# Post-cross-attention layer norm finished on GpSimd, and the last context chunk transposed between the two output-projection groups

A Trainium2 kernel in raw Bass, reviewed for correctness before it was run.

## The reference

~~~python
import numpy as np
import jax
import jax.numpy as jnp
def _softmax(x, axis=-1):
    return jax.nn.softmax(x, axis=axis)
def _gelu(x):
    return jax.nn.gelu(x, approximate=True)
def _silu(x):
    return jax.nn.silu(x)
def _sigmoid(x):
    return jax.nn.sigmoid(x)
def _layernorm(x, axis=-1, eps=1e-05):
    m = jnp.mean(x, axis=axis, keepdims=True)
    v = jnp.var(x, axis=axis, keepdims=True)
    return (x - m) / jnp.sqrt(v + eps)
def _scatter_add(tgt, idx, src, axis=0):
    return tgt.at[idx].add(src)
def _segment_sum(src, seg, n):
    return jax.ops.segment_sum(src, seg, n)
kernel_name = 'mk_decoder_postln_d1_seqx_r8_0b9aef'
def setup_inputs(seed: int=0):
    np.random.seed(seed)
    _w = jnp.asarray
    def _rec_inputs():
        import jax
        import jax.numpy as jnp
        _rk = jax.random.key(seed)
        x = 7.22e-05 + 1 * jax.random.normal(jax.random.fold_in(_rk, 1), (16, 256, 128), jnp.float32)
        _lenS = 256 - jax.random.randint(jax.random.fold_in(_rk, 7), (16,), 0, max(1, 256 // 4) + 1, jnp.int32)
        _lenS2 = 1601 - jax.random.randint(jax.random.fold_in(_rk, 8), (16,), 0, max(1, 1601 // 4) + 1, jnp.int32)
        _ctx_1024P = jax.random.normal(jax.random.fold_in(_rk, 11), (16, 16, 128), jnp.float32)
        _ctx_1024c = jax.random.dirichlet(jax.random.fold_in(_rk, 511), 0.3 * jnp.ones((16,), jnp.float32), (16, 1601))
        _ctx_1024t = jnp.einsum('bsk,bkd->bsd', _ctx_1024c, _ctx_1024P)
        _ctx_1024t = _ctx_1024t * jax.lax.rsqrt(jnp.mean(jnp.square(_ctx_1024t)) + 1e-12) * 0.953939
        ctx_1024 = 4.13588e-05 + 0.999923 * (_ctx_1024t + 0.3 * jax.random.normal(jax.random.fold_in(_rk, 611), (16, 1601, 128), jnp.float32))
        return (x, ctx_1024)
    x, ctx_1024 = _rec_inputs()
    def _L0_attn_setup():
        import jax, jax.numpy as jnp
        import numpy as np
        D_MODEL = 128
        def bitlinear(x, weight):
            scale = jnp.clip(jnp.mean(jnp.abs(weight), axis=1, keepdims=True), 1e-05, None)
            w_q = jnp.clip(jnp.round(weight / scale), -1.0, 1.0)
            w = weight + jax.lax.stop_gradient(w_q * scale - weight)
            return x @ w.T
        def rmsnorm(x, w, eps=1e-06):
            return x * jax.lax.rsqrt(jnp.mean(x * x, axis=-1, keepdims=True) + eps) * w
        key = jax.random.key(seed)
        ks = jax.random.split(key, 6)
        D = D_MODEL
        std = np.sqrt(2.0 / D)
        return {'x': jax.random.normal(ks[0], (4, 512, D), dtype=jnp.float32), 'Wr': jax.random.normal(ks[1], (D, D), dtype=jnp.float32) * std, 'Wk': jax.random.normal(ks[2], (D, D), dtype=jnp.float32) * std, 'Wv': jax.random.normal(ks[3], (D, D), dtype=jnp.float32) * std, 'Wo': jax.random.normal(ks[4], (D, D), dtype=jnp.float32) * std, 'decay': jnp.ones((D,), dtype=jnp.float32) * 0.99, 'ln_w': jnp.ones((D,), dtype=jnp.float32)}
    _L0_attn_all = _L0_attn_setup()
    _L0_attn_in = {k: v for k, v in _L0_attn_all.items() if k in ('Wr', 'Wk', 'Wv', 'Wo', 'decay', 'ln_w')}
    del _L0_attn_all
    def _L0_xattn_setup():
        import jax, jax.numpy as jnp
        import numpy as np
        B, LQ, LK = (4, 256, 256)
        DIM = 128
        H, D = (16, 64)
        AD = H * D
        SCALE = 1.0 / np.sqrt(D).astype(np.float32)
        key = jax.random.key(seed)
        ks = jax.random.split(key, 12)
        init = lambda k, shape, fan_in: jax.random.normal(k, shape, jnp.float32) / np.sqrt(fan_in).astype(np.float32)
        return {'x': jax.random.normal(ks[0], (B, LQ, DIM), jnp.float32), 'embeds': jax.random.normal(ks[1], (B, LK, DIM), jnp.float32), 'Wq': init(ks[2], (DIM, AD), DIM), 'bq': jnp.zeros((AD,), jnp.float32), 'Wk': init(ks[3], (DIM, AD), DIM), 'bk': jnp.zeros((AD,), jnp.float32), 'Wv': init(ks[4], (DIM, AD), DIM), 'bv': jnp.zeros((AD,), jnp.float32), 'Wo': init(ks[5], (AD, DIM), AD), 'bo': jnp.zeros((DIM,), jnp.float32)}
    _L0_xattn_all = _L0_xattn_setup()
    _L0_xattn_in = {k: v for k, v in _L0_xattn_all.items() if k in ('Wq', 'bq', 'Wk', 'bk', 'Wv', 'bv', 'Wo', 'bo')}
    del _L0_xattn_all
    def _L0_ffn_setup():
        import math
        import jax, jax.numpy as jnp
        import numpy as np
        B, S, D, F, E = (8, 256, 128, 512, 8)
        CAPACITY_FACTOR = 1.0
        key = jax.random.key(seed)
        k1, k2, k3, k4 = jax.random.split(key, 4)
        x = jax.random.normal(k1, (B, S, D), dtype=jnp.float32)
        Wr = jax.random.normal(k2, (D, E), dtype=jnp.float32) * (1.0 / math.sqrt(D))
        W1 = jax.random.normal(k3, (E, D, F), dtype=jnp.float32) * (1.0 / math.sqrt(D))
        W2 = jax.random.normal(k4, (E, F, D), dtype=jnp.float32) * (1.0 / math.sqrt(F))
        return {'x': x, 'Wr': Wr, 'W1': W1, 'W2': W2}
    _L0_ffn_all = _L0_ffn_setup()
    _L0_ffn_in = {k: v for k, v in _L0_ffn_all.items() if k in ('Wr', 'W1', 'W2')}
    del _L0_ffn_all
    return {'x': x, 'ctx_1024': ctx_1024, 'L0_attn_Wr': _L0_attn_in['Wr'], 'L0_attn_Wk': _L0_attn_in['Wk'], 'L0_attn_Wv': _L0_attn_in['Wv'], 'L0_attn_Wo': _L0_attn_in['Wo'], 'L0_attn_decay': _L0_attn_in['decay'], 'L0_attn_ln_w': _L0_attn_in['ln_w'], 'L0_xattn_Wq': _L0_xattn_in['Wq'], 'L0_xattn_bq': _L0_xattn_in['bq'], 'L0_xattn_Wk': _L0_xattn_in['Wk'], 'L0_xattn_bk': _L0_xattn_in['bk'], 'L0_xattn_Wv': _L0_xattn_in['Wv'], 'L0_xattn_bv': _L0_xattn_in['bv'], 'L0_xattn_Wo': _L0_xattn_in['Wo'], 'L0_xattn_bo': _L0_xattn_in['bo'], 'L0_ffn_Wr': _L0_ffn_in['Wr'], 'L0_ffn_W1': _L0_ffn_in['W1'], 'L0_ffn_W2': _L0_ffn_in['W2']}
def reference(x, ctx_1024, L0_attn_Wr, L0_attn_Wk, L0_attn_Wv, L0_attn_Wo, L0_attn_decay, L0_attn_ln_w, L0_xattn_Wq, L0_xattn_bq, L0_xattn_Wk, L0_xattn_bk, L0_xattn_Wv, L0_xattn_bv, L0_xattn_Wo, L0_xattn_bo, L0_ffn_Wr, L0_ffn_W1, L0_ffn_W2):
    import jax
    import jax.numpy as jnp
    def _L0_attn_ref(x, Wr, Wk, Wv, Wo, decay, ln_w):
        import jax, jax.numpy as jnp
        import numpy as np
        D_MODEL = 128
        def bitlinear(x, weight):
            scale = jnp.clip(jnp.mean(jnp.abs(weight), axis=1, keepdims=True), 1e-05, None)
            w_q = jnp.clip(jnp.round(weight / scale), -1.0, 1.0)
            w = weight + jax.lax.stop_gradient(w_q * scale - weight)
            return x @ w.T
        def rmsnorm(x, w, eps=1e-06):
            return x * jax.lax.rsqrt(jnp.mean(x * x, axis=-1, keepdims=True) + eps) * w
        B, T, D = x.shape
        r = jax.nn.sigmoid(bitlinear(x, Wr))
        k = bitlinear(x, Wk)
        v = bitlinear(x, Wv)
        dec = jax.nn.sigmoid(decay)
        kv = k * v
        positions = jnp.arange(T, dtype=x.dtype)
        log_decay = jnp.log(jnp.clip(dec, 1e-07, None))
        scale = jnp.exp(positions[:, None] * log_decay[None, :])
        scaled = kv / jnp.clip(scale, 1e-10, None)[None]
        cum = jnp.cumsum(scaled, axis=1)
        state = cum * scale[None]
        return bitlinear(rmsnorm(r * state, ln_w), Wo)
    def _L0_xattn_ref(x, embeds, Wq, bq, Wk, bk, Wv, bv, Wo, bo):
        import jax, jax.numpy as jnp
        import numpy as np
        B, LQ, LK = (4, 256, 256)
        DIM = 128
        H, D = (16, 64)
        AD = H * D
        SCALE = 1.0 / np.sqrt(D).astype(np.float32)
        b, lq, _ = x.shape
        lk = embeds.shape[1]
        q = (x @ Wq + bq).reshape(b, lq, H, D)
        k = (embeds @ Wk + bk).reshape(b, lk, H, D)
        v = (embeds @ Wv + bv).reshape(b, lk, H, D)
        scores = jnp.einsum('bqhd,bkhd->bhqk', q, k) * SCALE
        attn = jax.nn.softmax(scores, axis=-1)
        ctx = jnp.einsum('bhqk,bkhd->bqhd', attn, v).reshape(b, lq, AD)
        return ctx @ Wo + bo
    def _L0_ffn_ref(x, Wr, W1, W2):
        import math
        import jax, jax.numpy as jnp
        import numpy as np
        B, S, D, F, E = (8, 256, 128, 512, 8)
        CAPACITY_FACTOR = 1.0
        b, s, d = x.shape
        t = b * s
        cap = max(math.ceil(t * CAPACITY_FACTOR / E), 1)
        xf = x.reshape(t, d)
        probs = jax.nn.softmax(xf.astype(jnp.float32) @ Wr, axis=-1)
        eidx = jnp.argmax(probs, axis=-1)
        p_tok = jnp.take_along_axis(probs, eidx[:, None], axis=1)[:, 0]
        onehot = jax.nn.one_hot(eidx, E, dtype=jnp.int32)
        rank_all = jnp.cumsum(onehot, axis=0) - onehot
        rank = jnp.take_along_axis(rank_all, eidx[:, None], axis=1)[:, 0]
        keep = rank < cap
        slot = jnp.where(keep, rank, cap)
        dispatch = jnp.zeros((E, cap + 1), dtype=jnp.int32).at[eidx, slot].set(jnp.arange(t, dtype=jnp.int32))
        valid = jnp.zeros((E, cap + 1), dtype=bool).at[eidx, slot].set(keep)
        dispatch = dispatch[:, :cap]
        valid = valid[:, :cap]
        xe = xf[dispatch]
        h = jnp.maximum(jnp.einsum('ecd,edf->ecf', xe, W1), 0.0)
        ye = jnp.einsum('ecf,efd->ecd', h, W2)
        pe = p_tok[dispatch]
        ye = ye * (pe * valid.astype(ye.dtype))[:, :, None]
        y = jnp.zeros((t, d), dtype=x.dtype).at[dispatch.reshape(-1)].add(ye.reshape(E * cap, d).astype(x.dtype))
        return y.reshape(b, s, d)
    x = _layernorm(x + _L0_attn_ref(x, L0_attn_Wr, L0_attn_Wk, L0_attn_Wv, L0_attn_Wo, L0_attn_decay, L0_attn_ln_w), axis=-1)
    x = _layernorm(x + _L0_xattn_ref(x, ctx_1024, L0_xattn_Wq, L0_xattn_bq, L0_xattn_Wk, L0_xattn_bk, L0_xattn_Wv, L0_xattn_bv, L0_xattn_Wo, L0_xattn_bo), axis=-1)
    x = _layernorm(x + _L0_ffn_ref(x, L0_ffn_Wr, L0_ffn_W1, L0_ffn_W2), axis=-1)
    return x
_drawn_inputs = setup_inputs
def setup_inputs(seed=0):
    import zlib
    import numpy as np
    out = dict(_drawn_inputs(seed))
    spreads = {'L0_attn_decay': (0.9900000095367432, 0.2),
     'L0_attn_ln_w': (1.0, 0.2),
     'L0_xattn_bq': (0.0, 0.1),
     'L0_xattn_bk': (0.0, 0.1),
     'L0_xattn_bv': (0.0, 0.1),
     'L0_xattn_bo': (0.0, 0.1)}
    factors = {}
    for name, (base, spread) in spreads.items():
        noise = np.random.default_rng([zlib.crc32(name.encode()), seed]).standard_normal(out[name].shape)
        drawn = base * np.exp(spread * noise) if base else spread * noise
        out[name] = jnp.asarray(drawn.astype(out[name].dtype))
    for name, factor in factors.items():
        out[name] = (out[name] * factor).astype(out[name].dtype)
    return out
~~~

## The kernel before

This version passed the check below.

Parts that the change does not touch are left out, as marked.

~~~python
from contextlib import ExitStack
import concourse.bass as bass
from concourse import mybir
P = 128
F32 = mybir.dt.float32
F32R = mybir.dt.float32r
I32 = mybir.dt.int32
ALU = mybir.AluOpType
ACT = mybir.ActivationFunctionType
AX = mybir.AxisListType
HELD = 1
HELD_EXP = 4
class Chain:
    def __init__(self, eng, sem):
        self.eng, self.sem, self.base, self.steps = eng, sem, 0, 0
    def __call__(self, instruction):
        instruction.then_inc(self.sem, 1)
        self.steps += 1
        self.eng.wait_ge(self.sem, self.base + self.steps)
    def enter(self, turn, per_turn):
        self.start = self.base + self.steps
        self.base, self.steps, self.per_turn = self.start + turn * per_turn, 0, per_turn
# ... lines 23 to 25 left out
def decoder_layer(nc, x, ctx, Wr, Wk, Wv, Wo, decay, ln_w, xWq, xbq, xWk, xbk, xWv, xbv, xWo, xbo,
                  fWr, fW1, fW2, out):
    B, T, D = x.shape
    KEYS = ctx.shape[1]
    AD = xWq.shape[1]
    DH = 64
    H = AD // DH
    NJ = H // 2
    QT = T // P
    KT = -(-KEYS // P)
    KREM = KEYS - (KT - 1) * P
    NT = B * QT
    E = fWr.shape[1]
    F = fW1.shape[2]
    FC = F // P
    CAP = max(-(-B * T // E), 1)
    ST = CAP // P
    SLOTS = E * CAP
    AB = B // 2
    ATILES = 2 * QT
    AN = 2 * T
    SCALE = DH ** -0.5
    NG = NT // 4
    assert D == P and QT == 2 and H == 16 and CAP % P == 0 and B % 2 == 0 and ATILES == 4
    CH = (KEYS - 1) // 4
    assert 4 * CH + 1 == KEYS and CH % 2 == 0
    KEY0 = [0, CH, 2 * CH, 3 * CH]
    WID = [CH, CH, CH + 2, CH + 2]
    KPAD = KEYS + 1
    PART = [0, CH, 2 * CH, 3 * CH + 1, KEYS]
    xe_dram = nc.dram_tensor("slots_in", [SLOTS, D], F32, kind="Internal").ap()
    ye_dram = nc.dram_tensor("slots_out", [SLOTS + 1, D], F32, kind="Internal").ap()
    with ExitStack() as stack:
        def sb(name, shape, dt=F32):
            return stack.enter_context(nc.sbuf_tensor(name, shape, dt))
        def sem(name):
            return stack.enter_context(nc.semaphore(name))
        ps = stack.enter_context(nc.psum_tensor("ps", [P, 8, 512], F32))
# ... lines 64 to 107 left out
        xs = sb("xs", [P, 4, P])
        hrow = sb("hrow", [P, 4, P])
        x1s = sb("x1s", [P, 4, P])
        x1Ts = sb("x1Ts", [P, AN])
        ms = sb("ms", [P, 4])
        rms = sb("rms", [P, 4])
        stats = sb("stats", [P, 4, 6])
        mv = sb("mv", [P, 4, 2])
        ve = sb("ve", [P, 4])
        rstd = sb("rstd", [P, 4])
        pad = sb("pad", [P, 1])
        ctx_raw = sb("ctx_raw", [P, KT, P])
# ... lines 120 to 124 left out
        qb_cur = sb("qb_cur", [P, 2])
        q_f = sb("q_f", [P, 2, T])
        q_hi = sb("q_hi", [P, 2, T], F32R)
        q_lo = sb("q_lo", [P, 2, T], F32R)
        r_cur = sb("r_cur", [P, 1, 2 * QT])
        prob = sb("prob", [P, 2, KT * P])
        v_pair = sb("v_pair", [P, KT, P])
        mx = sb("mx", [P, 2, 4])
        nmx = sb("nmx", [P, 2])
        nbias = sb("nbias", [P, 2])
        esum = sb("esum", [P, 4, 4])
        den = sb("den", [P, 4])
        rden = sb("rden", [P, 4])
        rspread = sb("rspread", [P, QT, P])
        rdT = sb("rdT", [P, QT, P])
        heads_T = sb("heads_T", [P, NJ, T])
        logit = sb("logit", [P, NT, E])
        lm = sb("lm", [P, NT, E])
        ex = sb("ex", [P, NT, E])
        one_hot = sb("one_hot", [P, NT, E])
        rk = sb("rk", [P, NT, E])
        tot = sb("tot", [P, E, NT])
        cmask = sb("cmask", [P, E, NT])
        csum = sb("csum", [P, E, NT])
        tmax = sb("tmax", [P, NT])
        tden = sb("tden", [P, NT])
        ptok = sb("ptok", [P, NT])
        vmin = sb("vmin", [P, NT])
        rank = sb("rank", [P, NT])
        keep = sb("keep", [P, NT])
        slot = sb("slot", [P, NT])
# ... lines 156 to 191 left out
        a_x1 = sem("a_x1")
        a_x1_kept = sem("a_x1_kept")
        a_x1T_ps = sem("a_x1T_ps")
        a_x1T = sem("a_x1T")
        a_x1T_kept = sem("a_x1T_kept")
        a_r_ps = sem("a_r_ps")
        a_r = sem("a_r")
        ctx_in = sem("ctx_in")
        ctx_tr = sem("ctx_tr")
        ctx_hi_ok = sem("ctx_hi_ok")
# ... lines 202 to 207 left out
        q_hi_ok = sem("q_hi_ok")
        q_lo_ok = sem("q_lo_ok")
        scores = sem("scores")
        row_max = sem("row_max")
        exp_ok = sem("exp_ok")
        ring_full = sem("ring_full")
        ring_act = sem("ring_act")
        ring_dve = sem("ring_dve")
        rden_ok = sem("rden_ok")
        pv_ok = sem("pv_ok")
        rdT_ok = sem("rdT_ok")
        norm_ok = sem("norm_ok")
        y_ps = sem("y_ps")
        y_read = sem("y_read")
        b_var = sem("b_var")
        b_pow = sem("b_pow")
        x2_ok = sem("x2_ok")
        c_staged = sem("c_staged")
        c_tr = sem("c_tr")
        c_xT = sem("c_xT")
        c_logit = sem("c_logit")
        c_logit_kept = sem("c_logit_kept")
        c_lm = sem("c_lm")
        c_exp = sem("c_exp")
        c_hot = sem("c_hot")
        c_rank_ps = sem("c_rank_ps")
        c_dest = sem("c_dest")
        c_scatter = sem("c_scatter")
        f_in = [sem(f"f_in{i}") for i in range(2)]
        f_tr = sem("f_tr")
        f_xT = sem("f_xT")
# ... lines 239 to 248 left out
        RING = (4, 5, 7)
        NRB = len(RING)
        K_CHUNKS = [list(range(4 * c, min(4 * c + 4, KT))) for c in range(-(-KT // 4))]
        NC = len(K_CHUNKS)
        assert NC == 4
        CHUNKS = ([("v", 0, c) for c in range(NC)] + [("q", 0, 0)] +
                  [("t", u, c) for u in range(4) for c in range(NC)])
        NRING = len(CHUNKS)
        assert NRING % NRB == 0
        AT = {key: i for i, key in enumerate(CHUNKS)}
        BY_ACT = {("v", 0): 1, ("t", 0): 1, ("t", 1): 3, ("t", 2): 2, ("t", 3): 2}
        OWNER = ["query" if kind == "q" else "act" if c < BY_ACT[kind, u] else "dve" for kind, u, c in CHUNKS]
        RING_ACT = OWNER.count("act")
        RING_DVE = OWNER.count("dve")
        RING_FULL = RING_ACT + RING_DVE
        def filled(i):
            return i + 1 - OWNER[:i + 1].count("query")
        QBANK = RING[AT[("q", 0, 0)] % NRB]
        def emptied(i):
            return OWNER[:i + 1].count("act"), OWNER[:i + 1].count("dve")
        C_IN = ctx.rearrange("b k d -> (b k) d")
        block = stack.enter_context(nc.Block())
        @block.sync
        def _(sp):
# ... lines 273 to 298 left out
            def load_context(b):
                sp.dma_start(ctx_raw[:, 0:KT - 1, :], C_IN[bass.ds(b * KEYS, (KT - 1) * P)].rearrange(
                    "(t p) d -> p t d", p=P)).then_inc(ctx_in, 16)
                sp.dma_start(ctx_raw[0:KREM, KT - 1, :],
                             C_IN[bass.ds(b * KEYS + (KT - 1) * P, KREM)]).then_inc(ctx_in, 16)
            load_context(0)
            with sp.Fori(1, B) as b:
                sp.wait_ge(ctx_tr, b * NC + HELD)
                load_context(b)
            sp.wait_ge(ctx_tr, B * NC + HELD)
            load_context(0)
            sp.wait_ge(c_scatter, 16 * NT)
            with sp.Fori(0, E // 2) as i:
                for s in range(2):
                    sp.wait_ge(f_y, i * 2 + HELD)
                    sp.dma_start(xe[:, s, :, :], xe_dram[bass.ds(i * (2 * CAP) + s * CAP, CAP)].rearrange(
                        "(t p) d -> p t d", p=P)).then_inc(f_in[s], 16)
                    sp.dma_start(w1_sb[:, s, :], fW1[bass.ds(i * 2 + s, 1)].rearrange(
                        "o d f -> (o d) f")).then_inc(f_in[s], 16)
                    sp.dma_start(w2_sb[:, s, :, :], fW2[bass.ds(i * 2 + s, 1)].rearrange(
                        "o (c p) d -> p (o c) d", p=P)).then_inc(f_in[s], 16)
                for s in range(2):
                    sp.wait_ge(f_y_sb, i * 2 + s + 1 + HELD)
                    sp.dma_start(ye_dram[bass.ds(i * (2 * CAP) + s * CAP, CAP)].rearrange(
                        "(t p) d -> p t d", p=P), ye[:, s, :, :]).then_inc(f_out, 16)
            with sp.Fori(0, NG) as g:
                sp.wait_ge(g_ready, g + 1)
                sp.dma_start(out[bass.ds(g * 2, 2)].rearrange("b (t p) d -> p (b t) d", p=P),
                             x1s[:, :, :]).then_inc(g_out, 16)
            sp.wait_ge(g_out, 16 * NG + HELD)
        @block.gpsimd
        def _(pool):
            for held in (a_x1_kept,):
                pool.sem_inc(held, HELD)
            own = Chain(pool, pool_own)
            nc.gpsimd.memset(zeros[:, :], 0.0).then_inc(consts_ready, 1)
            own(nc.gpsimd.memset(ident[:, :], 0.0))
            nc.gpsimd.affine_select(out=ident[:, :], in_=ident[:, :], compare_op=ALU.not_equal, fill=1.0,
                                    base=0, pattern=[[-1, P]], channel_multiplier=1).then_inc(masks_ready, 1)
            own(nc.gpsimd.memset(tri[:, :], 0.0))
            nc.gpsimd.affine_select(out=tri[:, :], in_=tri[:, :], compare_op=ALU.is_ge, fill=1.0,
                                    base=0, pattern=[[-1, P]], channel_multiplier=1).then_inc(masks_ready, 1)
            nc.gpsimd.memset(ones[:, :], 1.0).then_inc(masks_ready, 1)
            nc.gpsimd.memset(minus_half[:, :], -0.5).then_inc(masks_ready, 1)
            nc.gpsimd.iota(iota8[:, :, :], pattern=[[0, NT], [1, E]], base=0, channel_multiplier=0,
                           allow_small_or_imprecise_dtypes=True).then_inc(masks_ready, 1)
            own(nc.gpsimd.memset(v_pair[:, KT - 1, :], 0.0))
            own(nc.gpsimd.memset(prob[:, 0, :], 0.0))
            nc.gpsimd.memset(prob[:, 1, :], 0.0).then_inc(masks_ready, 1)
            pool.wait_ge(masks_ready, 4)
            def power(dst, src, ready, count, done):
                pool.wait_ge(ready, count)
                nc.gpsimd.tensor_tensor(dst, src, minus_half[:, 0:src.shape[-1]], ALU.pow).then_inc(done, 1)
            with pool.Fori(0, AB) as i:
                power(rms[:, :], ms[:, :], a_var, i * 2 + 1, a_pow)
                power(rstd[:, :], ve[:, :], a_var, i * 2 + 2, a_pow)
                pool.wait_ge(a_x1, i + 1)
                nc.gpsimd.tensor_copy(x_all[:, bass.ds(i * 4, 4), :], x1s[:, :, :]).then_inc(a_x1_kept, 1)
            def stage_tokens(b):
                pool.wait_ge(q_ps, b * NJ + HELD)
                nc.gpsimd.tensor_copy(x1T_cur[:, :], x1T_all[:, bass.ds(b * T, T)]).then_inc(x1T_staged, 1)
            def stage_pair(pair, j):
                pool.wait_ge(consts_ready, 1)
                pool.wait_ge(q_ps, pair + HELD)
                pool.wait_ge(q_f_ok, pair + HELD)
                nc.gpsimd.tensor_copy(m_cur[:, :, :], m_tab[:, bass.ds(j * 2, 2), :]).then_inc(m_staged, 1)
                nc.gpsimd.tensor_copy(qb_cur[:, :], qb_tab[:, bass.ds(j * 2, 2)]).then_inc(m_staged, 1)
            pool.wait_ge(a_x1T_kept, AB + HELD)
            stage_tokens(0)
            with pool.Fori(0, NJ) as j:
                stage_pair(j, j)
            with pool.Fori(1, B) as b:
                stage_tokens(b)
                stage_pair(b * NJ, 0)
                power(rstd[:, 0:QT], ve[:, 0:QT], b_var, b, b_pow)
                with pool.Fori(1, NJ) as j:
                    stage_pair(b * NJ + j, j)
            stage_pair(B * NJ, 0)
            power(rstd[:, 0:QT], ve[:, 0:QT], b_var, B, b_pow)
            with pool.Fori(0, NG) as g:
                pool.wait_ge(x2_ok, B)
                pool.wait_ge(c_tr, g + HELD)
                nc.gpsimd.tensor_copy(hrow[:, :, :], x_all[:, bass.ds(g * 4, 4), :]).then_inc(c_staged, 1)
            pool.wait_ge(slots_zeroed, 16 * (SLOTS // P + 1))
            pool.wait_ge(c_dest, 1)
            for t in range(NT):
                nc.gpsimd.indirect_dma_start(
                    xe_dram[:, :], bass.IndirectOffsetOnAxis(ap=dest[:, t:t + 1], axis=0), x_all[:, t, :], None,
                    bounds_check=SLOTS - 1, oob_is_err=False).then_inc(c_scatter, 16)
            pool.wait_ge(f_out, 16 * E + HELD)
            for t in range(NT):
                nc.gpsimd.indirect_dma_start(
                    y_all[:, t, :], None, ye_dram[:, :], bass.IndirectOffsetOnAxis(ap=dest[:, t:t + 1], axis=0),
                    bounds_check=SLOTS, oob_is_err=False).then_inc(c_gather, 16)
            with pool.Fori(0, NG) as g:
                power(rstd[:, :], ve[:, :], g_var, g + 1, g_pow)
        @block.scalar
        def _(act):
            for held in (q_f_ok, a_x1T_kept, ring_act, f_relu,):
                act.sem_inc(held, HELD)
            act.sem_inc(exp_ok, HELD_EXP)
            copy = nc.scalar.copy
# ... lines 401 to 409 left out
            with act.Fori(0, AB) as i:
# ... lines 411 to 419 left out
                copy(x1Ts[:, :], ps[:, 6, :]).then_inc(a_x1T, 1)
                copy(x1T_all[:, bass.ds(i * AN, AN)], ps[:, 6, :]).then_inc(a_x1T_kept, 1)
            def query_out(n_pairs):
                act.wait_ge(q_ps, n_pairs + HELD)
# ... lines 424 to 431 left out
            query_high(1)
            def context_high(n_batches):
                for c, tiles in enumerate(K_CHUNKS):
                    n = sum(P if k < KT - 1 else KREM for k in tiles)
                    k0 = tiles[0] * P
                    act.wait_ge(ctx_tr, n_batches * NC + c + 1 + HELD)
                    copy(ctx_hi[:, k0:k0 + n], ps[:, RING[c % NRB], 0:n]).then_inc(ctx_hi_ok, 1)
                    copy(ctx_f[:, k0:k0 + n], ps[:, RING[c % NRB], 0:n]).then_inc(ctx_f_ok, 1)
            context_high(0)
            with act.Fori(0, B) as b:
                with act.Fori(0, NJ) as j:
                    pair = b * NJ + j
                    def ring(key):
# ... lines 445 to 454 left out
                        else:
                            copy(prob_T[:, u % 2, tiles[0]:tiles[-1] + 1, u // 2 * P:u // 2 * P + P],
                                 src[:, 0:len(tiles), :]).then_inc(ring_act, 1)
                    def exps(u):
                        act.wait_ge(row_max, pair * 4 + u + 1)
                        bias = nbias[:, u % 2:u % 2 + 1]
                        for c in range(4):
                            nc.scalar.activation(prob[:, u % 2, PART[c]:PART[c + 1]],
                                                 ps[:, c, PART[c] - KEY0[c]:PART[c + 1] - KEY0[c]], ACT.Exp,
                                                 bias=bias, accum_out=esum[:, u, c:c + 1]).then_inc(exp_ok, 1)
                    def spread(qt):
                        act.wait_ge(pv_ok, pair * 2 + qt + 1)
                        copy(rdT[:, qt, :], ps[:, 6, 2 * qt * P + P:2 * qt * P + 2 * P]).then_inc(rdT_ok, 1)
                    ring(("v", 0, 0))
                    exps(0)
# ... lines 470 to 501 left out
        def _(dve):
# ... lines 503 to 549 left out
            dve.wait_ge(setup_mm, 2)
            v.tensor_scalar(qb_tab[:, :], ps[:, 5, 0:H], SCALE, None, ALU.mult).then_inc(tables_dve, 1)
            v.tensor_scalar(kb_tab[:, :], ps[:, 5, H:2 * H], SCALE, None, ALU.mult).then_inc(tables_dve, 1)
            v.tensor_scalar(kb_const[:, :], ps[:, 5, 2 * H:3 * H], SCALE, None, ALU.mult).then_inc(tables_dve, 1)
            v.tensor_tensor(bo_all[:, :], ps[:, 6, 0:P], bo_b[:, :], ALU.add).then_inc(tables_dve, 1)
            dve.wait_ge(tables_dve, 4)
            def carry_wait():
                v.memset(pad[:, :], 0.0)
            def moments(tiles):
                for t in range(tiles):
                    last = v.bn_stats(stats[:, t, :], hrow[:, t, :])
                own(last)
                carry_wait()
                for t in range(tiles):
                    last = v.bn_aggr(mv[:, t, :], stats[:, t, :])
                own(last)
            flat = lambda a: a[:, :, :].rearrange("p b t -> p (b t)")
            with dve.Fori(0, AB) as i:
# ... lines 568 to 572 left out
                own(v.tensor_tensor_scan(t1[:, :], flat(carry), t2[:, :], 0.0, ALU.mult, ALU.add))
                v.tensor_tensor(t2[:, :], t1[:, :], flat(half_scale), ALU.mult).then_inc(a_r, 1)
                dve.wait_ge(a_r, i * 3 + 1 + HELD)
                v.scalar_tensor_tensor(y[:, :], th[:, :], 1.0, t2[:, :], ALU.add, ALU.mult).then_inc(a_y, 1)
                dve.wait_ge(a_o, i * 2 + 2)
                v.tensor_scalar(ms[:, :], ps[:, 5, 0:4], 1.0 / D, 1e-6, ALU.mult, ALU.add).then_inc(a_var, 1)
                dve.wait_ge(a_pow, i * 2 + 1)
                for t in range(4):
# ... lines 581 to 584 left out
                moments(4)
                v.tensor_scalar(ve[:, :], mv[:, :, 1], 1e-5, None, ALU.add).then_inc(a_var, 1)
                dve.wait_ge(a_pow, i * 2 + 2)
                dve.wait_ge(a_x1_kept, i + HELD)
                dve.wait_ge(a_x1T_ps, i + HELD)
                for t in range(4):
# ... lines 591 to 594 left out
                for bb in range(2):
                    for qt in range(QT):
                        t = bb * QT + qt
                        last = v.tensor_tensor(r_all[:, bass.ds(i * 2 * NJ + bb * NJ, NJ), 2 * qt:2 * qt + 2],
                                               ps[:, 7, t * H:t * H + H].rearrange("p (j h) -> p j h", h=2),
                                               kb_const[:, :].rearrange("p (j h) -> p j h", h=2), ALU.add)
# ... lines 601 to 603 left out
            def query_low(n_pairs):
                dve.wait_ge(q_hi_ok, n_pairs)
                v.tensor_tensor(q_lo[:, :, :], q_f[:, :, :], q_hi[:, :, :].bitcast(F32), ALU.subtract)\
                    .then_inc(q_lo_ok, 1)
            query_low(1)
            PAIR_STEPS = 1 + 4 * 2 + 2 * 2
            def context_low(n_batches):
                for c, tiles in enumerate(K_CHUNKS):
                    n = sum(P if k < KT - 1 else KREM for k in tiles)
                    k0 = tiles[0] * P
                    dve.wait_ge(ctx_f_ok, n_batches * NC + c + 1)
                    v.tensor_tensor(ctx_lo[:, k0:k0 + n], ctx_f[:, k0:k0 + n],
                                    ctx_hi[:, k0:k0 + n].bitcast(F32), ALU.subtract).then_inc(ctx_lo_ok, 1)
            def stage_r(pair):
                own(v.tensor_copy(r_cur[:, :, :], r_all[:, bass.ds(pair, 1), :]))
            context_low(0)
            own(v.memset(r_all[:, B * NJ:B * NJ + 1, :], 0.0))
            own(v.tensor_copy(r_cur[:, :, :], r_all[:, 0:1, :]))
            with dve.Fori(0, B) as b:
                start = own.base + own.steps
                EPI = 1 + 2 + 1
                with dve.Fori(0, NJ) as j:
                    pair = b * NJ + j
                    own.base, own.steps = start + b * (NJ * PAIR_STEPS + EPI) + j * PAIR_STEPS, 0
                    def ring(key):
                        i = AT[key]
                        if OWNER[i] != "dve":
                            return
                        kind, u, c = key
                        dve.wait_ge(ring_full, pair * RING_FULL + filled(i))
                        src = ps[:, RING[i % NRB], :].rearrange("p (k n) -> p k n", n=P)
                        tiles = K_CHUNKS[c]
                        if kind == "v":
                            rows = KREM if tiles[-1] == KT - 1 else P
                            v.tensor_copy(v_pair[0:rows, tiles[0]:tiles[-1] + 1, :],
                                          src[0:rows, 0:len(tiles), :]).then_inc(ring_dve, 1)
                        else:
                            v.tensor_copy(prob_T[:, u % 2, tiles[0]:tiles[-1] + 1, u // 2 * P:u // 2 * P + P],
                                          src[:, 0:len(tiles), :]).then_inc(ring_dve, 1)
                    def maxima(u):
                        s = u % 2
# ... lines 645 to 649 left out
                        r = r_cur[:, 0, u:u + 1]
                        v.scalar_tensor_tensor(nbias[:, s:s + 1], nmx[:, s:s + 1], r, r, ALU.subtract,
                                               ALU.add).then_inc(row_max, 1)
                    def row_sums(qt):
                        dve.wait_ge(exp_ok, pair * 16 + 8 * qt + 8 + HELD_EXP)
                        own(v.tensor_reduce(den[:, 2 * qt:2 * qt + 2], esum[:, 2 * qt:2 * qt + 2, :], AX.X, ALU.add))
                        own(v.reciprocal(rden[:, 2 * qt:2 * qt + 2], den[:, 2 * qt:2 * qt + 2]))
                        v.tensor_copy(rspread[:, qt, :].rearrange("p (h d) -> p h d", h=2),
                                      rden[:, 2 * qt:2 * qt + 2, None].broadcast_to([P, 2, DH])).then_inc(rden_ok, 1)
                    def normalise(qt):
                        dve.wait_ge(rdT_ok, pair * 2 + qt + 1)
                        v.tensor_tensor(heads_T[:, bass.ds(j, 1), qt * P:qt * P + P],
                                        ps[:, 6, 2 * qt * P:2 * qt * P + P].rearrange("p (a n) -> p a n", a=1),
                                        rdT[:, qt:qt + 1, :], ALU.mult).then_inc(norm_ok, 1)
                    maxima(0)
                    for c in range(NC):
                        ring(("v", 0, c))
                    maxima(1)
                    for c in range(NC):
                        ring(("t", 0, c))
                    maxima(2)
                    row_sums(0)
                    for c in range(NC):
                        ring(("t", 1, c))
                    maxima(3)
                    for c in range(NC):
                        ring(("t", 2, c))
                    row_sums(1)
                    normalise(0)
                    query_low(pair + 2)
                    dve.wait_ge(row_max, pair * 4 + 4)
                    stage_r(pair + 1)
                    for c in range(NC):
                        ring(("t", 3, c))
                    normalise(1)
                assert own.steps == PAIR_STEPS, own.steps
                own.base, own.steps = start + b * (NJ * PAIR_STEPS + EPI) + NJ * PAIR_STEPS, 0
                context_low(b + 1)
                dve.wait_ge(y_ps, b + 1)
                dve.wait_ge(a_x1_kept, AB + HELD)
                own(v.tensor_tensor(hrow[:, 0:QT, :], ps[:, 6, 0:QT * P].rearrange("p (t n) -> p t n", n=P),
                                    bo_all[:, None, :].broadcast_to([P, QT, P]), ALU.add))
                v.tensor_tensor(hrow[:, 0:QT, :], hrow[:, 0:QT, :], x_all[:, bass.ds(b * QT, QT), :], ALU.add)\
                    .then_inc(y_read, 1)
                dve.wait_ge(y_read, b + 1 + HELD)
                moments(QT)
                v.tensor_scalar(ve[:, 0:QT], mv[:, 0:QT, 1], 1e-5, None, ALU.add).then_inc(b_var, 1)
                dve.wait_ge(b_pow, b + 1)
                for qt in range(QT):
                    last = v.tensor_scalar(hrow[:, qt, :], hrow[:, qt, :], mv[:, qt, 0:1], rstd[:, qt:qt + 1],
                                           ALU.subtract, ALU.mult)
                own(last)
                carry_wait()
                v.tensor_copy(x_all[:, bass.ds(b * QT, QT), :], hrow[:, 0:QT, :]).then_inc(x2_ok, 1)
                assert own.steps == EPI, own.steps
            own.base, own.steps = start + B * (NJ * PAIR_STEPS + EPI), 0
            dve.wait_ge(x2_ok, B)
            with dve.Fori(0, NG) as g:
                dve.wait_ge(c_logit, g + 1)
                carry_wait()
                v.tensor_copy(logit[:, bass.ds(g * 4, 4), :],
                              ps[:, 1, 0:4 * E].rearrange("p (t e) -> p t e", e=E)).then_inc(c_logit_kept, 1)
            dve.wait_ge(c_logit_kept, NG + HELD)
            over = lambda a: a[:, :, None].broadcast_to([P, NT, E])
            own(v.tensor_reduce(tmax[:, :], logit[:, :, :], AX.X, ALU.max))
            v.tensor_tensor(lm[:, :, :], logit[:, :, :], over(tmax), ALU.subtract).then_inc(c_lm, 1)
            dve.wait_ge(c_lm, 1)
            own(v.tensor_scalar(rk[:, :, :], lm[:, :, :], 0.0, None, ALU.is_ge))
            own(v.scalar_tensor_tensor(one_hot[:, :, :].rearrange("p t e -> p (t e)"),
                                       rk[:, :, :].rearrange("p t e -> p (t e)"), -float(E),
                                       iota8[:, :, :].rearrange("p t e -> p (t e)"), ALU.mult, ALU.add))
            own(v.tensor_reduce(vmin[:, :], one_hot[:, :, :], AX.X, ALU.min))
            v.tensor_tensor(rk[:, :, :], one_hot[:, :, :], over(vmin), ALU.is_equal).then_inc(c_hot, 1)
# ... lines 723 to 729 left out
            own(v.tensor_tensor_scan(csum[:, :, :].rearrange("p e t -> p (e t)"),
                                     cmask[:, :, :].rearrange("p e t -> p (e t)"),
                                     tot[:, :, :].rearrange("p e t -> p (e t)"), 0.0, ALU.mult, ALU.add))
            own(v.tensor_tensor(cmask[:, :, :], csum[:, :, :], tot[:, :, :], ALU.subtract))
            own(v.tensor_tensor(lm[:, :, :], ps[:, 0, 0:NT * E].rearrange("p (t e) -> p t e", e=E),
                                cmask[:, :, :].rearrange("p e t -> p t e"), ALU.add))
            own(v.tensor_tensor(ex[:, :, :], lm[:, :, :], rk[:, :, :], ALU.mult))
            own(v.tensor_reduce(rank[:, :], ex[:, :, :], AX.X, ALU.add))
            own(v.tensor_scalar(keep[:, :], rank[:, :], float(CAP), None, ALU.is_lt))
# ... lines 739 to 750 left out
            with dve.Fori(0, NG) as g:
# ... lines 752 to 759 left out
                moments(4)
                v.tensor_scalar(ve[:, :], mv[:, :, 1], 1e-5, None, ALU.add).then_inc(g_var, 1)
                dve.wait_ge(g_pow, g + 1)
                dve.wait_ge(g_out, g * 16 + HELD)
# ... lines 764 to 769 left out
        def _(pe):
# ... lines 771 to 825 left out
                last.then_inc(a_x1T_ps, 1)
                pe.wait_ge(a_x1T, i + 1)
                pe.wait_ge(a_r, i * 3 + HELD)
                for t in range(4):
                    last = mm(ps[:, 7, t * H:t * H + H], x1Ts[:, t * P:t * P + P], kb_tab[:, :], start=True, stop=True)
                last.then_inc(a_r_ps, 1)
            pe.wait_ge(a_r, AB * 3 + HELD)
            pe.wait_ge(a_x1T_kept, AB + HELD)
            def queries():
                for h in range(2):
                    last = mm(ps[:, QBANK, h * T:h * T + T], m_cur[:, h, :], x1T_cur[:, :], start=True, stop=True)
                last.then_inc(q_ps, 1)
            pe.wait_ge(x1T_staged, 1)
            pe.wait_ge(m_staged, 2)
            queries()
            def context(n_batches):
                pe.wait_ge(ctx_in, n_batches * 32 + 32)
                for c, tiles in enumerate(K_CHUNKS):
                    if c >= NRB:
                        pe.wait_ge(ctx_f_ok, n_batches * NC + c - NRB + 1)
                    for n, k in enumerate(tiles):
                        rows = P if k < KT - 1 else KREM
                        last = tr(ps[:, RING[c % NRB], n * P:n * P + rows], ctx_raw[0:rows, k, :],
                                  ident[0:rows, 0:rows])
                    last.then_inc(ctx_tr, 1)
            pe.wait_ge(q_f_ok, 1 + HELD)
            context(0)
            EARLY = 1
            with pe.Fori(0, B) as b:
                with pe.Fori(0, NJ) as j:
                    pair = b * NJ + j
                    def unit_scores(u):
                        h, q0 = u % 2, u // 2 * P
                        for c in range(4):
                            pe.wait_ge(exp_ok, pair * 16 + 4 * (u - 1) + c + 1 + HELD_EXP)
                            o = ps[:, c, 0:WID[c]]
                            k0, k1 = KEY0[c], KEY0[c] + WID[c]
                            mm(o, q_hi[:, h, q0:q0 + P], ctx_hi[:, k0:k1], start=True, stop=False)
                            mm(o, q_hi[:, h, q0:q0 + P], ctx_lo[:, k0:k1], start=False, stop=False)
                            mm(o, q_lo[:, h, q0:q0 + P], ctx_hi[:, k0:k1], start=False, stop=True)\
                                .then_inc(scores, 1)
                    def ring(key):
# ... lines 868 to 881 left out
                        bank = RING[i % NRB]
                        for n, k in enumerate(K_CHUNKS[c]):
                            if kind == "v":
                                rows = P if k < KT - 1 else KREM
# ... lines 886 to 890 left out
                    def transposed(u):
                        for c in range(NC):
                            parts = next(n for n in range(1, 5) if PART[n] >= min(KEYS, (K_CHUNKS[c][-1] + 1) * P))
                            pe.wait_ge(exp_ok, pair * 16 + 4 * u + parts + HELD_EXP)
                            ring(("t", u, c))
                    def values(qt, chunks, last_filled):
                        col = 2 * qt * P
                        for c in chunks:
                            i = AT["t", 2 * qt + 1, c]
                            if i > last_filled - NRB:
# ... lines 901 to 903 left out
                                else:
                                    pe.wait_ge(ring_dve, pair * RING_DVE + nd + HELD)
                            for k, h in ((k, h) for k in K_CHUNKS[c] for h in range(2)):
                                mm(ps[h * DH:h * DH + DH, 6, col:col + P], v_pair[:, k, h * DH:h * DH + DH],
                                   prob_T[:, h, k, qt * P:qt * P + P], start=(k == 0), stop=(k == KT - 1))
                        if c == NC - 1:
                            pe.wait_ge(rden_ok, pair * 2 + qt + 1)
                            tr(ps[:, 6, col + P:col + 2 * P], rspread[:, qt, :], ident[:, :]).then_inc(pv_ok, 1)
                    pe.wait_ge(ctx_f_ok, b * NC + NC)
                    pe.wait_ge(ctx_lo_ok, b * NC + NC)
                    pe.wait_ge(q_lo_ok, pair + 1 + HELD)
                    unit_scores(0)
                    for c in range(NC):
                        ring(("v", 0, c))
                    unit_scores(1)
                    ring(("q", 0, 0))
                    transposed(0)
                    pe.wait_ge(norm_ok, pair * 2 + HELD)
                    pe.wait_ge(y_read, b + HELD)
                    unit_scores(2)
                    transposed(1)
                    values(0, range(0, EARLY), AT["t", 1, NC - 1])
                    unit_scores(3)
                    transposed(2)
                    values(0, range(EARLY, NC), AT["t", 2, NC - 1])
                    transposed(3)
                    pe.wait_ge(norm_ok, pair * 2 + 1 + HELD)
                    values(1, range(NC), AT["t", 3, NC - 1])
                context(b + 1)
                pe.wait_ge(norm_ok, b * (2 * NJ) + 2 * NJ + HELD)
                for qt in range(QT):
                    for jj in range(NJ):
                        last = mm(ps[:, 6, qt * P:qt * P + P], heads_T[:, jj, qt * P:qt * P + P],
                                  wo_rows[:, jj, :], start=(jj == 0), stop=(jj == NJ - 1))
                last.then_inc(y_ps, 1)
            pe.wait_ge(y_read, B + HELD)
            pe.wait_ge(q_lo_ok, B * NJ + 1 + HELD)
            with pe.Fori(0, NG) as g:
                pe.wait_ge(c_staged, g + 1)
                for t in range(4):
                    last = tr(ps[:, 0, t * P:t * P + P], hrow[:, t, :], ident[:, :])
                last.then_inc(c_tr, 1)
                pe.wait_ge(c_xT, g + 1)
                pe.wait_ge(c_logit_kept, g + HELD)
                for t in range(4):
                    last = mm(ps[:, 1, t * E:t * E + E], x1Ts[:, t * P:t * P + P], fwr_sb[:, :], start=True, stop=True)
                last.then_inc(c_logit, 1)
            pe.wait_ge(c_hot, 1)
            hot = rk[:, :, :].rearrange("p t e -> p (t e)")
            mm(ps[:, 0, 0:NT * E], tri[:, :], hot, start=True, stop=True).then_inc(c_rank_ps, 1)
# ... lines 954 to 973 left out
_INS = ['x', 'ctx_1024', 'L0_attn_Wr', 'L0_attn_Wk', 'L0_attn_Wv', 'L0_attn_Wo', 'L0_attn_decay', 'L0_attn_ln_w',
        'L0_xattn_Wq', 'L0_xattn_bq', 'L0_xattn_Wk', 'L0_xattn_bk', 'L0_xattn_Wv', 'L0_xattn_bv', 'L0_xattn_Wo',
        'L0_xattn_bo', 'L0_ffn_Wr', 'L0_ffn_W1', 'L0_ffn_W2']
def kernel(**inputs):
# ... lines 978 to 983 left out
    for name in _INS:
        a = _np.ascontiguousarray(inputs[name])
        arrays[f"in_{name}_dram"] = a
        args.append(nc.dram_tensor(f"in_{name}_dram", a.shape, _mybir.dt.from_np(a.dtype), kind="ExternalInput").ap())
    shape = inputs["x"].shape
    args.append(nc.dram_tensor("out_0_dram", shape, _mybir.dt.float32, kind="ExternalOutput").ap())
# ... lines 990 to 993 left out
~~~

## The change

The tail of the second layer norm (normalise, store into `x_all`) moves from the Vector engine to GpSimd, so that Vector can go on to the next batch as soon as it has published mean and variance. A new buffer `x2_rows` holds the normalised rows, and `x2_ok` becomes a GpSimd semaphore that Vector checks before it reuses `hrow`. On TensorE the fourth chunk of the next batch's context transposes is issued between the two halves of the output projection, so that the wait for a free ring bank is covered by matmuls.

~~~diff
--- before.py
+++ after.py
@@ -136,8 +136,9 @@
         den = sb("den", [P, 4])
         rden = sb("rden", [P, 4])
         rspread = sb("rspread", [P, QT, P])
         rdT = sb("rdT", [P, QT, P])
+        x2_rows = sb("x2_rows", [P, QT, P])
         heads_T = sb("heads_T", [P, NJ, T])
         logit = sb("logit", [P, NT, E])
         lm = sb("lm", [P, NT, E])
         ex = sb("ex", [P, NT, E])
@@ -219,9 +220,9 @@
         norm_ok = sem("norm_ok")
         y_ps = sem("y_ps")
         y_read = sem("y_read")
         b_var = sem("b_var")
-        b_pow = sem("b_pow")
+        x2_rows_ok = sem("x2_rows_ok")
         x2_ok = sem("x2_ok")
         c_staged = sem("c_staged")
         c_tr = sem("c_tr")
         c_xT = sem("c_xT")
@@ -327,9 +328,9 @@
                              x1s[:, :, :]).then_inc(g_out, 16)
             sp.wait_ge(g_out, 16 * NG + HELD)
         @block.gpsimd
         def _(pool):
-            for held in (a_x1_kept,):
+            for held in (a_x1_kept, x2_ok,):
                 pool.sem_inc(held, HELD)
             own = Chain(pool, pool_own)
             nc.gpsimd.memset(zeros[:, :], 0.0).then_inc(consts_ready, 1)
             own(nc.gpsimd.memset(ident[:, :], 0.0))
@@ -362,22 +363,31 @@
                 pool.wait_ge(q_ps, pair + HELD)
                 pool.wait_ge(q_f_ok, pair + HELD)
                 nc.gpsimd.tensor_copy(m_cur[:, :, :], m_tab[:, bass.ds(j * 2, 2), :]).then_inc(m_staged, 1)
                 nc.gpsimd.tensor_copy(qb_cur[:, :], qb_tab[:, bass.ds(j * 2, 2)]).then_inc(m_staged, 1)
+            def finish_norm(b, n_batches):
+                pool.wait_ge(b_var, n_batches)
+                own(nc.gpsimd.tensor_tensor(rstd[:, 0:QT], ve[:, 0:QT], minus_half[:, 0:QT], ALU.pow))
+                for qt in range(QT):
+                    last = nc.gpsimd.tensor_scalar(x2_rows[:, qt, :], hrow[:, qt, :], mv[:, qt, 0:1],
+                                                   rstd[:, qt:qt + 1], ALU.subtract, ALU.mult)
+                last.then_inc(x2_rows_ok, 1)
+                pool.wait_ge(x2_rows_ok, n_batches)
+                nc.gpsimd.tensor_copy(x_all[:, bass.ds(b * QT, QT), :], x2_rows[:, :, :]).then_inc(x2_ok, 1)
             pool.wait_ge(a_x1T_kept, AB + HELD)
             stage_tokens(0)
             with pool.Fori(0, NJ) as j:
                 stage_pair(j, j)
             with pool.Fori(1, B) as b:
                 stage_tokens(b)
                 stage_pair(b * NJ, 0)
-                power(rstd[:, 0:QT], ve[:, 0:QT], b_var, b, b_pow)
+                finish_norm(b - 1, b)
                 with pool.Fori(1, NJ) as j:
                     stage_pair(b * NJ + j, j)
             stage_pair(B * NJ, 0)
-            power(rstd[:, 0:QT], ve[:, 0:QT], b_var, B, b_pow)
+            finish_norm(B - 1, B)
             with pool.Fori(0, NG) as g:
-                pool.wait_ge(x2_ok, B)
+                pool.wait_ge(x2_ok, B + HELD)
                 pool.wait_ge(c_tr, g + HELD)
                 nc.gpsimd.tensor_copy(hrow[:, :, :], x_all[:, bass.ds(g * 4, 4), :]).then_inc(c_staged, 1)
             pool.wait_ge(slots_zeroed, 16 * (SLOTS // P + 1))
             pool.wait_ge(c_dest, 1)
@@ -620,9 +630,9 @@
             own(v.memset(r_all[:, B * NJ:B * NJ + 1, :], 0.0))
             own(v.tensor_copy(r_cur[:, :, :], r_all[:, 0:1, :]))
             with dve.Fori(0, B) as b:
                 start = own.base + own.steps
-                EPI = 1 + 2 + 1
+                EPI = 1 + 2
                 with dve.Fori(0, NJ) as j:
                     pair = b * NJ + j
                     own.base, own.steps = start + b * (NJ * PAIR_STEPS + EPI) + j * PAIR_STEPS, 0
                     def ring(key):
@@ -686,25 +696,19 @@
                 own.base, own.steps = start + b * (NJ * PAIR_STEPS + EPI) + NJ * PAIR_STEPS, 0
                 context_low(b + 1)
                 dve.wait_ge(y_ps, b + 1)
                 dve.wait_ge(a_x1_kept, AB + HELD)
+                dve.wait_ge(x2_ok, b + HELD)
                 own(v.tensor_tensor(hrow[:, 0:QT, :], ps[:, 6, 0:QT * P].rearrange("p (t n) -> p t n", n=P),
                                     bo_all[:, None, :].broadcast_to([P, QT, P]), ALU.add))
                 v.tensor_tensor(hrow[:, 0:QT, :], hrow[:, 0:QT, :], x_all[:, bass.ds(b * QT, QT), :], ALU.add)\
                     .then_inc(y_read, 1)
                 dve.wait_ge(y_read, b + 1 + HELD)
                 moments(QT)
                 v.tensor_scalar(ve[:, 0:QT], mv[:, 0:QT, 1], 1e-5, None, ALU.add).then_inc(b_var, 1)
-                dve.wait_ge(b_pow, b + 1)
-                for qt in range(QT):
-                    last = v.tensor_scalar(hrow[:, qt, :], hrow[:, qt, :], mv[:, qt, 0:1], rstd[:, qt:qt + 1],
-                                           ALU.subtract, ALU.mult)
-                own(last)
-                carry_wait()
-                v.tensor_copy(x_all[:, bass.ds(b * QT, QT), :], hrow[:, 0:QT, :]).then_inc(x2_ok, 1)
                 assert own.steps == EPI, own.steps
             own.base, own.steps = start + B * (NJ * PAIR_STEPS + EPI), 0
-            dve.wait_ge(x2_ok, B)
+            dve.wait_ge(x2_ok, B + HELD)
             with dve.Fori(0, NG) as g:
                 dve.wait_ge(c_logit, g + 1)
                 carry_wait()
                 v.tensor_copy(logit[:, bass.ds(g * 4, 4), :],
@@ -837,20 +841,21 @@
                 last.then_inc(q_ps, 1)
             pe.wait_ge(x1T_staged, 1)
             pe.wait_ge(m_staged, 2)
             queries()
-            def context(n_batches):
-                pe.wait_ge(ctx_in, n_batches * 32 + 32)
-                for c, tiles in enumerate(K_CHUNKS):
+            def context(n_batches, chunks):
+                for c in chunks:
+                    if c == 0:
+                        pe.wait_ge(ctx_in, n_batches * 32 + 32)
                     if c >= NRB:
                         pe.wait_ge(ctx_f_ok, n_batches * NC + c - NRB + 1)
-                    for n, k in enumerate(tiles):
+                    for n, k in enumerate(K_CHUNKS[c]):
                         rows = P if k < KT - 1 else KREM
                         last = tr(ps[:, RING[c % NRB], n * P:n * P + rows], ctx_raw[0:rows, k, :],
                                   ident[0:rows, 0:rows])
                     last.then_inc(ctx_tr, 1)
             pe.wait_ge(q_f_ok, 1 + HELD)
-            context(0)
+            context(0, range(NC))
             EARLY = 1
             with pe.Fori(0, B) as b:
                 with pe.Fori(0, NJ) as j:
                     pair = b * NJ + j
@@ -928,14 +933,16 @@
                     values(0, range(EARLY, NC), AT["t", 2, NC - 1])
                     transposed(3)
                     pe.wait_ge(norm_ok, pair * 2 + 1 + HELD)
                     values(1, range(NC), AT["t", 3, NC - 1])
-                context(b + 1)
+                context(b + 1, range(NC - 1))
                 pe.wait_ge(norm_ok, b * (2 * NJ) + 2 * NJ + HELD)
                 for qt in range(QT):
                     for jj in range(NJ):
                         last = mm(ps[:, 6, qt * P:qt * P + P], heads_T[:, jj, qt * P:qt * P + P],
                                   wo_rows[:, jj, :], start=(jj == 0), stop=(jj == NJ - 1))
+                    if qt == 0:
+                        context(b + 1, [NC - 1])
                 last.then_inc(y_ps, 1)
             pe.wait_ge(y_read, B + HELD)
             pe.wait_ge(q_lo_ok, B * NJ + 1 + HELD)
             with pe.Fori(0, NG) as g:
~~~

## The check

The check is the build for the chip, then a run in the instruction-level simulator with its race detector on. The run must end, and the outputs must be finite and agree with the reference within bounds. The ways it can end:

A. it passes
B. a data race: two accesses to the same memory (SBUF, PSUM or DRAM) that nothing orders, a PSUM bank conflict among them
C. a semaphore race: a wait that different increments can meet, or an increment or clear that is not ordered with a wait and can change what the wait sees
D. deadlock or hang: instructions wait on each other for ever, whether the build finds the cycle, the simulator stops, or the run times out
E. NaN or inf turns up in an output or on the way
F. wrong values: finite, but they differ from the reference by more than the check allows
G. a read of memory that was never written or still holds another tile's data, or an access out of bounds
H. the build refuses the kernel: no space, an operand or instruction that the hardware rules do not allow, or a check of the builder such as low-precision accumulation
I. the chip stops the program with an error

## The review, before the run

**GpSimd power to normalise (`rstd`).** This is the riskiest part. `finish_norm` writes `rstd` with `own(nc.gpsimd.tensor_tensor(rstd[:, 0:QT], ..., ALU.pow))`. The two `tensor_scalar` instructions behind it read `rstd[:, qt:qt + 1]` as a pointer scalar, and the only thing between them is the wait that `own` emits.

`Chain.__call__` waits for `self.base + self.steps`. On GpSimd `base` is 0, and four earlier calls (`ident`, `tri`, `v_pair`, `prob[:, 0]`) leave `steps` at 4. The body of `with pool.Fori(1, B) as b` is traced once, so its wait is the constant `pool_own >= 5`.
- Trip b=1: the semaphore stands at 4 and the power raises it to 5. The wait really orders the pair.
- Trip b=2: the semaphore already stands at 5, so the wait passes before the second power completes. Every later trip does the same.
- The call after the loop waits for 6 while the semaphore already stands at 19.

No other wait lies between the power and the reads. `b_var` is waited on before the power and `x2_rows_ok` after the normalise. The old code waited for `b_pow` at `b + 1`, which moved with the batch. Vector's chain sets `own.base` from `b` and `j` for this reason, and `Chain.enter` exists for it. GpSimd calls neither.

Program order on one engine does not appear to be enough. This kernel waits on the engine's own semaphore for same-engine hazards, even write after read: `dve.wait_ge(row_max, pair * 4 + 4)` before `stage_r`. On GpSimd it puts `own` between the `ident` memset and its `affine_select`. From the second trip the read of `rstd` is unordered with its write.

**`x2_rows`.** The last `tensor_scalar` increments `x2_rows_ok`, and the copy waits for `n_batches`, which moves with the trip. Reuse is ordered through `x2_ok`, Vector's `dve.wait_ge(x2_ok, b + HELD)`, then `b_var`. Safe, given in-order completion of the two `tensor_scalar`s.

**`hrow`, `mv`, `ve`.** Vector rewrites them only after `x2_ok >= b + HELD`, which follows GpSimd's copy for batch b-1. GpSimd reads them after `b_var >= n_batches`. Safe.

**`x_all`.** Vector's read for batch b precedes `b_var`; GpSimd's write follows it. The later staging and routing wait for `B + HELD`, and 1 + 16 increments arrive. Safe.

**Vector's counts.** `EPI = 1 + 2` matches one `own` on `hrow` and two in `moments`.

**Deadlock.** `finish_norm(b - 1, b)` stands where the old power stood. It needs only Vector's epilogue of batch b-1, and that needs `x2_ok >= b - 1 + HELD` from the call before. No cycle.

**Context split.** Chunks 0 to 2 fill banks 4, 5 and 7. Chunk 3 returns to bank 4 after `ctx_f_ok >= n_batches * NC + 1`, when ScalarE has made both copies of chunk 0. The projection accumulates in bank 6; its first group is closed before the transposes and the second opens after them. `ctx_tr` still gets four increments per batch. `last` inside `context` is local, so `y_ps` stays on the final projection matmul. Safe.

**Shapes, numerics, space.** The operands are fp32 in SBUF and the formula is unchanged. `(b - 1) * QT` runs from 0 to 28, and the last call uses 30. `x2_rows` adds 1 KiB per partition. No GpSimd operand is in PSUM.

**Semaphore race.** `pool_own` is raised and awaited by GpSimd alone. The stale wait is already met and is not ambiguous, so the damage is to data ordering.

The place that deserves least trust is the `own(...)` in `finish_norm`, from its second trip on.

Chances: A 8%, B 80%, C 4%, D 2%, E 1%, F 2%, G 1%, H 2%, I 0%.

Forecast: B

## The result

The version failed with a data race.

~~~text
RaceCondition: Single-core race (core 0)
READ(rstd) without proper synchronization with prior op WRITE(rstd) which is Pool instruction #82, but this READ is only synchronized with Pool instructions through #81.
Prior Instruction I-322 :  PL TensorTensor wait:S[b_var]>=R[Pool_Pool___fori_299_i_snap_302] out=[dt.float32@rstd_set:[[4, 128], [1, 2]]] in=[dt.float32@ve_set:[[4, 128], [1, 2]], dt.float32@minus_half_set:[[4, 128], [1, 2]]] op=AluOpType.pow  update:S[pool_own]++1
Current Instruction I-324 :  PL TensorScalarPtr wait:S[pool_own]>=5 out=[dt.float32@x2_rows_set:[[256, 128], [1, 128]]] in=[dt.float32@hrow_set:[[512, 128], [1, 128]], dt.float32@mv_set:[[8, 128], [1, 1]], dt.float32@rstd_set:[[4, 128], [1, 1]]] op0=AluOpType.subtract reverse0=False op1=AluOpType.mult reverse1=False apply_transpose=False is_tensor_scalar_addr=False is_scalar_tensor_tensor=False is_tensor_tensor_scan=False negate_second_output=False 
~~~

## The repair

A later version passed the same check. Against the failing version:

~~~diff
--- before.py
+++ after.py
@@ -215,18 +215,19 @@
         ring_act = sem("ring_act")
         ring_dve = sem("ring_dve")
         rden_ok = sem("rden_ok")
         pv_ok = sem("pv_ok")
         rdT_ok = sem("rdT_ok")
         norm_ok = sem("norm_ok")
         y_ps = sem("y_ps")
         y_read = sem("y_read")
         b_var = sem("b_var")
+        b_pow = sem("b_pow")
         x2_rows_ok = sem("x2_rows_ok")
         x2_ok = sem("x2_ok")
         c_staged = sem("c_staged")
         c_tr = sem("c_tr")
         c_xT = sem("c_xT")
         c_logit = sem("c_logit")
         c_logit_kept = sem("c_logit_kept")
         c_lm = sem("c_lm")
         c_exp = sem("c_exp")
@@ -359,20 +360,20 @@
                 pool.wait_ge(q_ps, b * NJ + HELD)
                 nc.gpsimd.tensor_copy(x1T_cur[:, :], x1T_all[:, bass.ds(b * T, T)]).then_inc(x1T_staged, 1)
             def stage_pair(pair, j):
                 pool.wait_ge(consts_ready, 1)
                 pool.wait_ge(q_ps, pair + HELD)
                 pool.wait_ge(q_f_ok, pair + HELD)
                 nc.gpsimd.tensor_copy(m_cur[:, :, :], m_tab[:, bass.ds(j * 2, 2), :]).then_inc(m_staged, 1)
                 nc.gpsimd.tensor_copy(qb_cur[:, :], qb_tab[:, bass.ds(j * 2, 2)]).then_inc(m_staged, 1)
             def finish_norm(b, n_batches):
-                pool.wait_ge(b_var, n_batches)
-                own(nc.gpsimd.tensor_tensor(rstd[:, 0:QT], ve[:, 0:QT], minus_half[:, 0:QT], ALU.pow))
+                power(rstd[:, 0:QT], ve[:, 0:QT], b_var, n_batches, b_pow)
+                pool.wait_ge(b_pow, n_batches)
                 for qt in range(QT):
                     last = nc.gpsimd.tensor_scalar(x2_rows[:, qt, :], hrow[:, qt, :], mv[:, qt, 0:1],
                                                    rstd[:, qt:qt + 1], ALU.subtract, ALU.mult)
                 last.then_inc(x2_rows_ok, 1)
                 pool.wait_ge(x2_rows_ok, n_batches)
                 nc.gpsimd.tensor_copy(x_all[:, bass.ds(b * QT, QT), :], x2_rows[:, :, :]).then_inc(x2_ok, 1)
             pool.wait_ge(a_x1T_kept, AB + HELD)
             stage_tokens(0)
             with pool.Fori(0, NJ) as j:
~~~

## Which parts matter

Each of these was run through the same check:

- only the part of the repair at lines 224 to 224 (from `x2_rows_ok = sem("x2_rows_ok")`) of the failing version: failed with a data race, as before

## Why

**The fault.** `finish_norm` orders its power before its normalise with the GpSimd chain: `own(nc.gpsimd.tensor_tensor(rstd[:, 0:QT], ve[:, 0:QT], minus_half[:, 0:QT], ALU.pow))`. `Chain.__call__` emits `self.eng.wait_ge(self.sem, self.base + self.steps)`. On GpSimd, `base` is never set after `Chain(pool, pool_own)`, so it stays 0. `steps` is a Python counter that moves only when the code is traced.

Four chain calls come earlier: the memsets of `ident`, `tri`, `v_pair[:, KT - 1, :]` and `prob[:, 0, :]`. The call in the body of `with pool.Fori(1, B) as b` is therefore the fifth, and the body is traced once. The wait is the constant 5, and the tool prints exactly that: `wait:S[pool_own]>=5`.

With B = 16 the loop makes 15 trips.
- On the first trip `pool_own` stands at 4 and the power raises it to 5, so the wait covers that power.
- On the second trip it already stands at 5. The wait is met by the first trip's increment and says nothing of the second power.
- Every later trip is the same. The call after the loop waits for 6 while the semaphore already stands at 19.

The message shows the two ends of the gap. I-322 is the power that writes `rstd` with `update:S[pool_own]++1`. I-324 is the normalise that reads `rstd` as a pointer scalar. The read is "only synchronized with Pool instructions through #81", while the write is #82. By the arithmetic, the second trip is the earliest that can be reported. The message does not name its trip.

No other wait stands between the pair. `pool.wait_ge(b_var, n_batches)` comes before the power, and `pool.wait_ge(x2_rows_ok, n_batches)` comes after both normalise instructions. The race detector does not count program order on GpSimd as ordering for this pair.

The reach to #81 may come through the `b_var` wait, since Vector's epilogue follows work that used GpSimd's earlier copies. Part of that path is in lines left out, so this is an inference.

**The repair.** Two lines in `finish_norm` do the work. `power(rstd[:, 0:QT], ve[:, 0:QT], b_var, n_batches, b_pow)` makes the power increment `b_pow`, and `pool.wait_ge(b_pow, n_batches)` waits for a target that moves with the trip. `b_pow` starts at 0 and rises by one per call. The calls pass 1 to 15 in the loop and B = 16 after it, so each wait can be met only once that call's own power has completed. This is a real ordering and not a silencing of the check.

`b_pow = sem("b_pow")` only supplies the semaphore. The run with that line alone failed with a data race, as before. The `finish_norm` hunk alone would use an undeclared name; it was not run. The `b_var` wait has only moved inside `power`, with the same target.

The later version keeps `x2_rows`, the `x2_ok` counts with `HELD`, `EPI = 1 + 2` and the split `context`, and it passed. None of them caused the failure. Keeping `own` and deriving `own.base` from `b`, as Vector does, with a matching base after the loop, should also work; not run.

## On a chip

The evidence does not settle this. The Trainium skill, "GPSIMD Engine Reference", says completion does not hold back the next Pool instruction and reports stale reads where a different core wrote the partitions, but here each core would read `rstd` on partitions it wrote itself, a case the page does not decide. If such a read were stale, the rows would be normalised with the previous batch's `rstd`, giving finite wrong values.

## The review in hindsight

The forecast and the cause were both right. The deciding step was to ask what the wait hidden in `own` compares against inside a loop: "The body of `with pool.Fori(1, B) as b` is traced once, so its wait is the constant `pool_own >= 5`." It counted the four earlier chain calls, carried the value into the second trip, and got the very threshold the tool printed.

It then checked that no other wait could cover the pair, and set the new code against the old `b_pow` wait at `b + 1` and against Vector, which resets `own.base` from `b` and `j`. Its reason for not trusting program order came from the kernel's own habit of waiting on an engine's own semaphore, which the detector confirmed for this pair.

It also kept the data race apart from a semaphore race, since the stale wait is already met rather than ambiguous. The parts it called safe are unchanged in the version that passed.

## What to carry to other kernels

When a helper that counts semaphore steps in Python is called inside a device loop, write out the threshold it emits and compare it with the semaphore's value on the second trip. Where the loop body itself makes the increment and nothing clears or lowers the semaphore, a constant threshold can cover the first trip's increment at most, so for the wait to cover later trips its threshold has to move with the loop index. When a consumer in such a loop moves onto the producer's own engine, check that the old cross-engine wait has been replaced by one whose target moves with the trip, or by an explicit drain. The detector demanded such an ordering between two consecutive dependent GpSimd instructions.
